# A change to a kernel

A Trainium2 kernel in Tile for eight cores. Each change is traced through the code before it is run; then its result is given, and at the end why.

## The inputs

From the reference program:

~~~python
kernel_name = 'mk_adaln_d1_jaxref_r8_6333e3'
~~~

The reference program's inputs, by name, type and shape, before any split over the cores:

~~~text
L0_attn_x: bfloat16 [16, 256, 128]
L0_attn_W_in: bfloat16 [128, 512]
L0_attn_conv_w: bfloat16 [256, 4]
L0_attn_conv_b: bfloat16 [256]
L0_attn_W_x: bfloat16 [256, 96]
L0_attn_W_dt: bfloat16 [64, 256]
L0_attn_b_dt: bfloat16 [256]
L0_attn_A_log: bfloat16 [256, 16]
L0_attn_D: bfloat16 [256]
L0_attn_W_out: bfloat16 [256, 128]
L0_ffn_Wq: bfloat16 [16, 64, 128]
L0_ffn_Wk: bfloat16 [16, 64, 128]
L0_ffn_Wv: bfloat16 [8, 64, 128]
L0_ffn_Ws: bfloat16 [16, 8, 128]
L0_ffn_Wd: bfloat16 [16, 8, 128]
L0_ffn_Wo: bfloat16 [8, 128, 64]
L0_c: bfloat16 [16, 128]
L0_wmod: bfloat16 [128, 768]
~~~

## The kernel

This version passes the check below.

~~~python
import concourse.bass as bass
from concourse import mybir
F32 = mybir.dt.float32
F16 = mybir.dt.float16
BF16 = mybir.dt.bfloat16
ALU = mybir.AluOpType
AF = mybir.ActivationFunctionType
AX = mybir.AxisListType
_M = ("core_a", "core_b", "hbm")
def input_shard_spec():
    return {"L0_attn_x": (_M, None, None), "L0_c": (_M, None)}
def kernel(tc, ins, outs):
    nc = tc.nc
    V, S, G, T = nc.vector, nc.scalar, nc.gpsimd, nc.tensor
    with (
        tc.sbuf_pool(name="const", bufs=1) as cp,
        tc.sbuf_pool(name="work", bufs=2) as wp,
        tc.psum_pool(name="pmm", bufs=2) as pmm,
        tc.psum_pool(name="pss", bufs=3) as pss,
        tc.psum_pool(name="pso", bufs=2) as pso,
        tc.psum_pool(name="psy", bufs=1) as psy,
    ):
        S.preload_act_table_set("natural_log_exp_and_others")
        def mm(shape, dt=F32):
            return pmm.tile(shape, dt, name="mm", tag="mm")
        def fm(shape, dt=F32):
            return pss.tile(shape, dt, name="fm", tag="fm")
        xt = cp.tile([128, 4, 128], BF16, name="xt")
        for b in range(2):
            nc.sync.dma_start(
                out=xt[:, 2 * b : 2 * b + 2, :], in_=ins["L0_attn_x"][b, :, :].rearrange("(p j) c -> p j c", j=2)
            )
        cT = cp.tile([128, 2], BF16, name="cT")
        S.dma_start(out=cT[:], in_=ins["L0_c"][:, :].rearrange("b c -> c b"))
        wmod = cp.tile([128, 768], BF16, name="wmod")
        S.dma_start(out=wmod[:], in_=ins["L0_wmod"][:, :])
        cwb = wp.tile([128, 256, 4], BF16, name="cwb", tag="PM", bufs=1)
        nc.sync.dma_start(
            out=cwb[:].rearrange("p d j -> p (d j)"),
            in_=ins["L0_attn_conv_w"][:, :].rearrange("(o d) j -> o (d j)", o=1).broadcast_to([128, 1024]),
        )
        win = cp.tile([128, 512], BF16, name="win")
        nc.sync.dma_start(out=win[:], in_=ins["L0_attn_W_in"][:, :])
        vecs = cp.tile([128, 3, 2], BF16, name="vecs")
        for i, n in enumerate(("L0_attn_conv_b", "L0_attn_b_dt", "L0_attn_D")):
            G.dma_start(out=vecs[:, i, :], in_=ins[n][:].rearrange("(k p) -> p k", p=128))
        wx = cp.tile([128, 2, 96], BF16, name="wx")
        nc.sync.dma_start(out=wx[:], in_=ins["L0_attn_W_x"][:, :].rearrange("(k p) n -> p k n", p=128))
        wdt = cp.tile([64, 256], BF16, name="wdt")
        nc.sync.dma_start(out=wdt[:], in_=ins["L0_attn_W_dt"][:, :])
        alog = cp.tile([128, 2, 16], BF16, name="alog")
        nc.sync.dma_start(out=alog[:], in_=ins["L0_attn_A_log"][:, :].rearrange("(k p) n -> p k n", p=128))
        wout = cp.tile([128, 2, 128], BF16, name="wout")
        nc.sync.dma_start(out=wout[:], in_=ins["L0_attn_W_out"][:, :].rearrange("(k p) n -> p k n", p=128))
        wraw = wp.tile([128, 22, 128], BF16, name="wraw", tag="P", bufs=1)
        for base, n, cnt in ((20, "L0_ffn_Ws", 1), (21, "L0_ffn_Wd", 1), (16, "L0_ffn_Wv", 4), (0, "L0_ffn_Wq", 8), (8, "L0_ffn_Wk", 8)):
            nc.sync.dma_start(
                out=wraw[:, base : base + cnt, :],
                in_=ins[n][:, :, :].rearrange("h d c -> (h d) c").rearrange("(k p) c -> p k c", p=128),
            )
        wor = cp.tile([128, 4, 2, 64], BF16, name="wor")
        for a in range(2):
            nc.sync.dma_start(out=wor[:, :, a, :], in_=ins["L0_ffn_Wo"][a * 4 : a * 4 + 4, :, :].rearrange("e f d -> f e d"))
        warm = wp.tile([128, 512], BF16, name="warm", tag="g2", bufs=1)
        V.memset(warm[:], 0.0)
        i32 = cp.tile([128, 128], F32, name="i32")
        G.memset(i32[:], 0.0)
        G.affine_select(out=i32[:], in_=i32[:], compare_op=ALU.not_equal, fill=1.0, base=0, pattern=[[-1, 128]], channel_multiplier=1)
        eps = cp.tile([128, 1], F32, name="eps")
        V.memset(eps[:], 1e-5)
        dabuf = [cp.tile([128, 4, 256], F32, name=f"dab{i}") for i in range(4)]
        hT = [cp.tile([128, 259], F32, name=f"hT{i}") for i in range(2)]
        for t in hT:
            V.memset(t[:, 0:3], 0.0)
        for t in dabuf:
            V.memset(t[:, :, 0:1], 0.0)
        for i in range(5):
            pw = psy.tile([128, 512], F32, name="py", tag="py")
            T.matmul(pw[:], warm[:, 0:128], warm[:], start=True, stop=True)
        def blockmask(t, blk, inner):
            G.memset(t[:], 1.0)
            n = 128 // blk
            G.affine_select(out=t[:], in_=t[:], compare_op=ALU.is_ge, fill=0.0, base=0, pattern=[[-blk, n], [0, inner]], channel_multiplier=1)
            G.affine_select(out=t[:], in_=t[:], compare_op=ALU.is_ge, fill=0.0, base=blk - 1, pattern=[[blk, n], [0, inner]], channel_multiplier=-1)
        def sigmoid_tail(out, tmp, tmp_in=None):
            V.tensor_scalar(tmp, tmp, 1e19, None, ALU.min)
            S.activation(tmp, tmp, AF.Ln, bias=1.0)
            S.activation(out, tmp, AF.Exp, scale=-1.0)
        def ln_stats(src2, tg):
            st = wp.tile([128, 2, 6], F32, name="st", tag="st" + tg)
            mv = wp.tile([128, 2, 2], F32, name="mv", tag="mv" + tg)
            for j in range(2):
                V.bn_stats(st[:, j, :], src2[:, j, :])
            for j in range(2):
                V.bn_aggr(mv[:, j, :], st[:, j, :])
            rs = wp.tile([128, 2], F32, name="rs", tag="rs" + tg)
            S.activation(rs[:], mv[:, :, 1], AF.Ln, bias=eps[:])
            S.activation(rs[:], rs[:], AF.Exp, scale=-0.5)
            return mv, rs
        def ln_T(src2, mv, rs, tg):
            xn = wp.tile([128, 2, 128], F32, name="xn", tag="xn" + tg, bufs=1)
            pt = fm([128, 256])
            for j in range(2):
                V.tensor_scalar(xn[:, j, :], src2[:, j, :], mv[:, j, 0:1], rs[:, j : j + 1], ALU.subtract, ALU.mult)
                T.transpose(pt[:, j * 128 : (j + 1) * 128], xn[:, j, :], i32[:])
            return pt
        st0 = ln_stats(xt[:, 0:2, :], "m")
        sct = cp.tile([128, 2], F32, name="sct")
        sgt = cp.tile([128, 2], F32, name="sgt")
        S.activation(sct[:], cT[:], AF.Exp, scale=-1.0)
        sigmoid_tail(sgt[:], sct[:])
        sc16 = cp.tile([128, 2], F16, name="sc16")
        V.tensor_tensor(sc16[:], sgt[:], cT[:], ALU.mult)
        pm_ = mm([128, 4, 2])
        for i, k in enumerate((0, 1, 3, 4)):
            T.matmul(pm_[:, i, :], wmod[:, k * 128 : (k + 1) * 128], sc16[:], start=True, stop=True)
        modT = cp.tile([128, 4, 2], F32, name="modT")
        pmv = pm_[:].rearrange("p (a s) b -> p s a b", s=2)
        mtv = modT[:].rearrange("p (a s) b -> p s a b", s=2)
        V.tensor_scalar(mtv[:, 1], pmv[:, 1], 1.0, None, ALU.add)
        V.tensor_copy(mtv[:, 0], pmv[:, 0])
        gbc = cp.tile([128, 4, 128], F32, name="gbc")
        def gates_broadcast():
            scB = wp.tile([128, 2, 128], F16, name="scB", tag="mk", bufs=1)
            for b in range(2):
                G.tensor_copy(scB[:, b, :], sc16[:, b : b + 1].broadcast_to([128, 128]))
            pg = fm([128, 4, 128])
            for b in range(2):
                for i, k in enumerate((2, 5)):
                    T.matmul(pg[:, b * 2 + i, :], scB[:, b, :], wmod[:, k * 128 : (k + 1) * 128], start=True, stop=True)
            graw = wp.tile([128, 4, 128], F32, name="graw", tag="gt", bufs=1)
            S.activation(gbc[:], pg[:], AF.Abs)
            V.tensor_scalar(graw[:], pg[:], 0.0, 2.0, ALU.is_ge, ALU.mult)
            V.tensor_scalar(gbc[:], gbc[:], 0.25, None, ALU.max)
            G.tensor_scalar(graw[:], graw[:], 1.0, -1.0, ALU.mult, ALU.add)
            G.tensor_tensor(gbc[:], graw[:], gbc[:], ALU.mult)
        wj = cp.tile([128, 4, 256], F32, name="wj")
        for k, e in ((0, G), (1, V)):
            wj_i = e.tensor_tensor(
                wj[:, :, k * 128 : (k + 1) * 128],
                win[:, k * 128 : (k + 1) * 128].rearrange("p (o d) -> p o d", o=1).broadcast_to([128, 4, 128]),
                cwb[:, k * 128 : (k + 1) * 128, :].rearrange("p d j -> p j d"),
                ALU.mult,
            )
        v32 = cp.tile([128, 3, 2], F32, name="v32")
        G.tensor_copy(v32[:], vecs[:])
        ncb = cp.tile([128, 2], F32, name="ncb")
        G.tensor_scalar(ncb[:], v32[:, 0, :], -1.0, 1.0, ALU.mult, ALU.mult)
        wx32 = cp.tile([128, 2, 96], F32, name="wx32")
        G.tensor_copy(wx32[:], wx[:])
        An = cp.tile([128, 2, 16], F32, name="An")
        S.activation(An[:], alog[:], AF.Exp)
        G.tensor_scalar(An[:], An[:], -1.0, 1.0, ALU.mult, ALU.mult)
        i16 = cp.tile([128, 128], F16, name="i16")
        G.tensor_copy(i16[:], i32[:])
        sel4 = wp.tile([128, 4, 128], F16, name="sel4", tag="sgv", bufs=1)
        G.memset(sel4[64:96], 0.0)
        G.affine_select(out=sel4[64:96], in_=sel4[64:96], compare_op=ALU.not_equal, fill=1.0, base=0, pattern=[[-1, 4], [0, 128]], channel_multiplier=1)
        wr32 = cp.tile([128, 256], F32, name="wr32")
        G.tensor_copy(wr32[:], win[:, 256:512])
        class Mamba:
            def __init__(self, b):
                self.b = b
            def pre(self, st):
                b, h = self.b, hT[self.b]
                pt = ln_T(xt[:, 2 * b : 2 * b + 2, :], *st, "m")
                V.tensor_scalar(h[:, 3:259].rearrange("c (p j) -> c j p", j=2), pt[:].rearrange("c (j p) -> c j p", j=2), modT[:, 1, b : b + 1], modT[:, 0, b : b + 1], ALU.mult, ALU.add)
                tmp = wp.tile([128, 2, 256], F32, name="tmp", bufs=1)
                sg = wp.tile([128, 2, 256], F32, name="sg", bufs=1)
                xs = self.xs = wp.tile([128, 2, 256], F32, name="xs")
                for k in range(2):
                    pc = mm([128, 256])
                    for j in range(4):
                        T.matmul(pc[:], wj[:, j, k * 128 : (k + 1) * 128], h[:, j : j + 256], start=(j == 0), stop=(j == 3))
                    S.activation(tmp[:, k, :], pc[:], AF.Exp, scale=-1.0, bias=ncb[:, k : k + 1])
                    sigmoid_tail(sg[:, k, :], tmp[:, k, :])
                    V.scalar_tensor_tensor(xs[:, k, :], pc[:], v32[:, 0, k : k + 1], sg[:, k, :], ALU.add, ALU.mult)
                px = mm([96, 256])
                for k in range(2):
                    T.matmul(px[:], wx32[:, k, :], xs[:, k, :], start=(k == 0), stop=(k == 1))
                dtr = self.dtr = wp.tile([64, 256], F16, name="dtr")
                S.copy(dtr[:], px[0:64, :])
                bc = wp.tile([128, 256], F16, name="bc")
                V.tensor_copy(bc[64:96, :], px[64:96, :])
                bcd = nc.dram_tensor(f"bcd{b}", [32, 256], F16)
                nc.sync.dma_start(out=bcd[:, :], in_=bc[64:96, :])
                BC = self.BC = wp.tile([128, 32, 256], F16, name="BC")
                for n0, nn in ((4, 4), (16, 4), (8, 8), (20, 12)) if b == 0 else ((0, 16), (16, 16)):
                    nc.sync.dma_start(
                        out=BC[:, n0 : n0 + nn, :], in_=bcd[n0 : n0 + nn, :].rearrange("(o n) t -> o n t", o=1).broadcast_to([128, nn, 256])
                    )
                self.pb = []
                if b == 0:
                    for i in range(2):
                        pb = fm([128, 2, 256])
                        for n in range(2):
                            T.matmul(pb[:, n, :], sel4[64:96, 2 * i + n, :], bc[64:96, :], start=True, stop=True)
                        self.pb.append(pb)
                self.dtt = wp.tile([128, 2, 256], F32, name="dtt")
                self.dx = wp.tile([128, 2, 256], F16, name="dx")
                self.y = wp.tile([128, 2, 256], F32, name="y", bufs=1)
            def dt(self, k):
                dtt, dx = self.dtt, self.dx
                pd = mm([128, 256])
                sp = wp.tile([128, 256], F32, name="sp", bufs=1)
                T.matmul(pd[:], wdt[:, k * 128 : (k + 1) * 128], self.dtr[:], start=True, stop=True)
                S.activation(sp[:], pd[:], AF.Exp, bias=v32[:, 1, k : k + 1])
                V.tensor_scalar(sp[:], sp[:], 1e18, None, ALU.min)
                S.activation(sp[:], sp[:], AF.Ln, bias=1.0)
                V.scalar_tensor_tensor(dtt[:, k, :], pd[:], v32[:, 1, k : k + 1], sp[:], ALU.add, ALU.max)
                V.tensor_tensor(dx[:, k, :], dtt[:, k, :], self.xs[:, k, :], ALU.mult)
            def res(self, k):
                if k == 0:
                    self.sr = wp.tile([128, 2, 256], F32, name="sr", bufs=1)
                pr = mm([128, 256])
                T.matmul(pr[:], wr32[:, k * 128 : (k + 1) * 128], hT[self.b][:, 3:259], start=True, stop=True)
                tmp = wp.tile([128, 256], F32, name="tmp2", bufs=1)
                S.activation(tmp[:], pr[:], AF.Exp, scale=-1.0)
                sigmoid_tail(tmp[:], tmp[:])
                V.tensor_tensor(self.sr[:, k, :], tmp[:], pr[:], ALU.mult)
            def step(self, k, q, dbe, hce):
                b, BC = self.b, self.BC
                if q == 0:
                    self.py = psy.tile([128, 256], F32, name="py", tag="py")
                py = self.py
                da = dabuf[(k * 4 + q) % 4]
                for n in range(4):
                    S.activation(da[:, n, 1:256], self.dtt[:, k, 1:256], AF.Exp, scale=An[:, k, q * 4 + n : q * 4 + n + 1])
                db = wp.tile([128, 4, 256], F16, name="db", bufs=3)
                dxk = self.dx[:, k : k + 1, :]
                if q == 0 and self.pb:
                    for i, pb in enumerate(self.pb):
                        if k == 0:
                            V.tensor_tensor(db[:, 2 * i : 2 * i + 2], dxk.broadcast_to([128, 2, 256]), pb[:], ALU.mult)
                            S.copy(BC[:, 2 * i : 2 * i + 2], pb[:])
                if not (k == 0 and q == 0 and self.pb):
                    dbe.tensor_tensor(db[:], dxk.broadcast_to([128, 4, 256]), BC[:, q * 4 : q * 4 + 4, :], ALU.mult)
                hs = wp.tile([128, 4, 256], F16, name="hs", bufs=3)
                sc = V.tensor_tensor_scan(
                    hs[:].rearrange("p n t -> p (n t)"), da[:].rearrange("p n t -> p (n t)"), db[:].rearrange("p n t -> p (n t)"), 0.0, ALU.mult, ALU.add
                )
                if k == 0 and q == 0:
                    self.first_scan = sc.ins
                hc = wp.tile([128, 4, 256], F16, name="hc", bufs=3)
                hce.tensor_tensor(hc[:], hs[:], BC[:, 16 + q * 4 : 16 + q * 4 + 4, :], ALU.mult)
                for n in range(4):
                    T.matmul(py[:], i16[:], hc[:, n, :], start=(q == 0 and n == 0), stop=(q == 3 and n == 3))
                if q == 3:
                    y = self.y
                    V.scalar_tensor_tensor(y[:, k, :], self.xs[:, k, :], v32[:, 2, k : k + 1], py[:], ALU.mult, ALU.add)
                    (G if k == 0 else V).tensor_tensor(y[:, k, :], y[:, k, :], self.sr[:, k, :], ALU.mult)
            def out(self):
                b, y = self.b, self.y
                po = psy.tile([128, 2, 128], F32, name="py", tag="py")
                for j in range(2):
                    for k in range(2):
                        T.matmul(po[:, j, :], y[:, k, :].rearrange("d (p j) -> d j p", j=2)[:, j], wout32[:, k, :], start=(k == 0), stop=(k == 1))
                x1 = cp.tile([128, 2, 128], F32, name=f"x1_{b}")
                for j in range(2):
                    V.tensor_tensor(x1[:, j], po[:, j], gbc[:, 2 * b, :], ALU.mult)
                    V.tensor_tensor(x1[:, j], x1[:, j], xt[:, 2 * b + j, :], ALU.add)
                return x1
        wT = cp.tile([128, 20, 128], BF16, name="wT")
        wg32 = cp.tile([128, 256], F32, name="wg32")
        woT = cp.tile([128, 4, 128], BF16, name="woT")
        def ffn_weights():
            for g0 in range(0, 20, 4):
                pt = fm([128, 4, 128], BF16)
                for i in range(4):
                    T.transpose(pt[:, i, :], wraw[:, g0 + i, :], ibf[:])
                S.copy(wT[:, g0 : g0 + 4, :], pt[:])
            pt = fm([128, 2, 128], BF16)
            for i in range(2):
                T.transpose(pt[:, i, :], wraw[:, 20 + i, :], ibf[:])
            S.copy(wg32[:], pt[:].rearrange("p a b -> p (a b)"))
            pt = fm([128, 4, 128], BF16)
            for i in range(4):
                T.transpose(pt[:, i, :], wor[:, i].rearrange("p a d -> p (a d)"), ibf[:])
            S.copy(woT[:], pt[:])
        OUT = [cp.tile([128, 2, 128], BF16, name=f"OUT{b}") for b in range(2)]
        RS = cp.tile([128, 4, 16], F32, name="RS")
        def head(t, h):
            return t[(h % 2) * 64 : (h % 2) * 64 + 64, h // 2, :]
        def score(P, h, qT, kT, neg_max=None):
            ps = fm([128, 2, 256])
            for j in range(2):
                T.matmul(ps[:, j, :], head(kT, h)[:, j * 128 : (j + 1) * 128], head(qT, h), start=True, stop=neg_max is None)
                if neg_max is not None:
                    T.matmul(ps[:, j, :], *neg_max(h), start=False, stop=True)
            S.activation(P[:, h], ps[:], AF.Exp, scale=0.125)
        def top2(gt, out):
            n = gt.shape[1]
            m1 = wp.tile([128, n], F32, name="m1")
            bcm = m1[:].rearrange("p (a o) -> p a o", o=1).broadcast_to([128, n, 8])
            g2 = wp.tile([128, n, 8], F32, name="g2", bufs=1)
            V.tensor_reduce(m1[:], gt, AX.X, ALU.max)
            V.tensor_tensor(g2[:], gt, bcm, ALU.is_ge)
            V.scalar_tensor_tensor(g2[:], g2[:], -1e30, gt, ALU.mult, ALU.add)
            V.tensor_reduce(m1[:], g2[:], AX.X, ALU.max)
            V.tensor_tensor(out, gt, bcm, ALU.is_ge)
        class Ffn:
            def __init__(self, b, x1):
                self.b, self.x1 = b, x1
                self.OX = [cp.tile([128, 16, 64], F16, name=f"OX{b}{i}") if b else wp.tile([128, 16, 64], F16, name="OX") for i in range(2)]
            def norm(self):
                b, x1 = self.b, self.x1
                self.h32 = wp.tile([128, 256], F32, name="h32", bufs=1)
                self.h16 = wp.tile([128, 256], F16, name="h16")
                pt = ln_T(x1, *ln_stats(x1, "f"), "f")
                V.tensor_scalar(self.h32[:], pt[:], modT[:, 3, b : b + 1], modT[:, 2, b : b + 1], ALU.mult, ALU.add)
                S.activation(self.h16[:], pt[:], AF.Identity, scale=modT[:, 3, b : b + 1], bias=modT[:, 2, b : b + 1])
            def gates(self):
                h32, h16 = self.h32, self.h16
                pgt = fm([128, 2, 256])
                for j in range(2):
                    T.matmul(pgt[:, j, :], h32[:, j * 128 : (j + 1) * 128], wg32[:], start=True, stop=True)
                gt = self.gt = wp.tile([128, 2, 32, 8], F32, name="gt", bufs=1)
                for s in range(2):
                    S.copy(gt[:, s].rearrange("p (j h) e -> p j (h e)", j=2), pgt[:, :, s * 128 : (s + 1) * 128])
                PM = self.PM = wp.tile([128, 2, 8, 80], F16, name="PM", bufs=1)
                for j in range(2):
                    pv = fm([128, 8, 64])
                    T.matmul(
                        pv[:].rearrange("p e d -> p (e d)"), h16[:, j * 128 : (j + 1) * 128], wT[:, 16:20, :].rearrange("p a b -> p (a b)"), start=True, stop=True
                    )
                    S.copy(PM[:, j, :, 0:64], pv[:])
            def mix(self):
                gt = self.gt
                self.mk = wp.tile([128, 32, 8], F32, name="mk", bufs=1)
                self.sgv = wp.tile([128, 32, 8], F32, name="sgv", bufs=1)
                S.activation(self.sgv[:], gt[:, 0], AF.Exp, scale=-1.0)
                sigmoid_tail(self.sgv[:], self.sgv[:])
                top2(gt[:, 0], self.mk[:])
            def bounce1(self):
                b, PM = self.b, self.PM
                pmd = nc.dram_tensor(f"pmd{b}", [16, 128, 80], F16)
                for j in range(2):
                    V.tensor_tensor(
                        PM[:, j, :, 64:80].rearrange("p e h -> p h e"), self.sgv[:, j * 16 : j * 16 + 16], self.mk[:, j * 16 : j * 16 + 16], ALU.mult
                    )
                nc.sync.dma_start(
                    out=pmd[:, :, :].rearrange("g (t e) k -> (g t) (e k)", t=16).rearrange("(j p) k -> p j k", p=128),
                    in_=PM[:].rearrange("p j e k -> p j (e k)"),
                )
                self.PMX = wp.tile([128, 16, 80], F16, name="PMX", bufs=1)
                nc.sync.dma_start(out=self.PMX[:], in_=pmd[:, :, :].rearrange("g p k -> p g k"))
            def vtile(self):
                self.VB = wp.tile([128, 2, 16, 65], F16, name="VB")
                G.memset(self.VB[:, :, :, 64:65], 1.0)
            def values_bounce(self):
                b, PMX, VB = self.b, self.PMX, self.VB
                vd = nc.dram_tensor(f"vd{b}", [32, 128, 64], F16)
                Vst = wp.tile([128, 32, 64], F16, name="Vst", bufs=1)
                for g0 in range(0, 16, 4):
                    L = wp.tile([128, 4, 16, 16], F16, name="L", tag="O", bufs=2)
                    G.tensor_tensor(
                        L[:],
                        PMX[:, g0 : g0 + 4, 64:80].rearrange("p g (o h) -> p g o h", o=1).broadcast_to([128, 4, 16, 16]),
                        d16[:].rearrange("p (o t) h -> p o t h", o=1).broadcast_to([128, 4, 16, 16]),
                        ALU.mult,
                    )
                    pv = pso.tile([128, 8, 64], F32, name="po", tag="po")
                    for g in range(4):
                        for hf in range(2):
                            T.matmul(
                                pv[:, g * 2 + hf, :],
                                L[:, g, hf * 8 : hf * 8 + 8, :].rearrange("p a b -> p (a b)"),
                                PMX[:, g0 + g, 0:64],
                                start=True,
                                stop=True,
                            )
                    S.copy(Vst[:, g0 * 2 : g0 * 2 + 8, :], pv[:])
                    if g0 % 8 == 4:
                        j = g0 // 8
                        nc.sync.dma_start(out=vd[j * 16 : j * 16 + 16, :, :].rearrange("g p d -> p g d"), in_=Vst[:, j * 16 : j * 16 + 16])
                        nc.sync.dma_start(
                            out=VB[:, j, :, 0:64], in_=vd[j * 16 : (j + 1) * 16, :, :].rearrange("g (t h) d -> (g t) h d", t=8)
                        )
            def mix_pairs(self):
                self.M2 = wp.tile([128, 2, 8, 16, 2], F16, name="M2", bufs=1)
                for j in range(2):
                    for r in range(2):
                        V.tensor_tensor(
                            self.M2[:, j, :, :, r].rearrange("p e h -> p h e"), self.sgv[:, j * 16 : j * 16 + 16], self.mk[:, j * 16 : j * 16 + 16], ALU.mult
                        )
            def values_direct(self, j):
                pv = [pso.tile([128, 8, 64], F32, name="po", tag="po") for _ in range(2)]
                for n, e in enumerate((6, 0, 1, 2, 7, 3, 4, 5)):
                    tmp = wp.tile([128, 16, 64], F16, name="db" if e >= 6 else "hc", bufs=3)
                    (G if e >= 6 else V).tensor_tensor(
                        tmp[:].rearrange("p h (d r) -> p h d r", r=2),
                        self.M2[:, j, e, :, :].rearrange("p h (o r) -> p h o r", o=1).broadcast_to([128, 16, 32, 2]),
                        self.PM[:, j, e : e + 1, 0:64].rearrange("p o (d r) -> p o d r", r=2).broadcast_to([128, 16, 32, 2]),
                        ALU.mult,
                    )
                    for hf in range(2):
                        T.matmul(pv[hf][:], i16[:], tmp[:, hf * 8 : hf * 8 + 8, :], start=(n == 0), stop=(n == 7))
                for hf in range(2):
                    S.copy(self.VB[:, j, hf * 8 : hf * 8 + 8, 0:64], pv[hf][:])
            def qk(self, *p0s):
                if 0 in p0s:
                    self.qT = wp.tile([128, 8, 256], F16, name="qT")
                    self.kT = wp.tile([128, 8, 256], F16, name="kT")
                    self.P = wp.tile([128, 16, 2, 256], BF16, name="P", tag="P", bufs=1)
                for p0 in p0s:
                    for base, dst in ((0, self.qT), (8, self.kT)):
                        pq = fm([128, 2, 256])
                        for i in range(2):
                            T.matmul(pq[:, i, :], wT[:, base + p0 + i, :], self.h16[:], start=True, stop=True)
                        if base == 0:
                            S.copy(dst[:, p0 : p0 + 2, :], pq[:])
                        else:
                            V.tensor_copy(dst[:, p0 : p0 + 2, :], pq[:])
            def scores(self, h0, h1):
                for h in range(h0, h1):
                    score(self.P, h, self.qT, self.kT)
            def out_masks(self):
                b = self.b
                MO = wp.tile([128, 32, 8], F16, name="MO", bufs=1)
                top2(self.gt[:, 1], MO[:])
                mod_ = nc.dram_tensor(f"mod{b}", [32, 128, 8], F16)
                nc.sync.dma_start(
                    out=mod_[:, :, :].rearrange("g (t h) e -> (g t) (h e)", t=8).rearrange("(j p) k -> p j k", p=128),
                    in_=MO[:].rearrange("p (j h) e -> p j (h e)", j=2),
                )
                MX = wp.tile([128, 32, 8], F16, name="MX", bufs=1)
                nc.sync.dma_start(out=MX[:], in_=mod_[:, :, :].rearrange("g p e -> p g e"))
                self.BD = [wp.tile([128, 16, 8, 8], F16, name="BD", bufs=4) for _ in range(2)]
                for i in range(2):
                    G.tensor_tensor(
                        self.BD[i][:],
                        MX[:, i * 16 : i * 16 + 16, :].rearrange("p g (o e) -> p g o e", o=1).broadcast_to([128, 16, 8, 8]),
                        d8[:].rearrange("p (o t) e -> p o t e", o=1).broadcast_to([128, 16, 8, 8]),
                        ALU.mult,
                    )
            def attend(self, i, main=True):
                b, P, VB = self.b, self.P, self.VB
                od = nc.dram_tensor(f"od{b}{i}{main}", [16, 128, 64], F16)
                ri = wp.tile([128, 16], F32, name="ri")
                O = wp.tile([128, 16, 64], F16, name="O", tag="O", bufs=2)
                for h0, nh in ((0, 6), (6, 5), (11, 5)):
                    po = pso.tile([128, nh, 65], F32, name="po", tag="po")
                    for h in range(nh):
                        for j in range(2):
                            T.matmul(po[:, h, :], P[:, h0 + h, j, i * 128 : (i + 1) * 128], VB[:, j, h0 + h, :], start=(j == 0), stop=(j == 1))
                    V.reciprocal(ri[:, h0 : h0 + nh], po[:, :, 64])
                    V.tensor_tensor(
                        O[:, h0 : h0 + nh, :], po[:, :, 0:64], ri[:, h0 : h0 + nh].rearrange("p (h o) -> p h o", o=1).broadcast_to([128, nh, 64]), ALU.mult
                    )
                    if main:
                        S.copy(RS[:, 2 * b + i, h0 : h0 + nh], po[:, :, 64])
                nc.sync.dma_start(out=od[:, :, :].rearrange("g (t h) d -> (g t) (h d)", t=8), in_=O[:].rearrange("p h d -> p (h d)"))
                nc.sync.dma_start(out=self.OX[i][:], in_=od[:, :, :].rearrange("g p d -> p g d"))
            def fin(self, i):
                b, OX, BD = self.b, self.OX[i], self.BD[i]
                pgx = mm([128, 16, 8, 4])
                for g in range(16):
                    for eh in range(2):
                        T.matmul(pgx[eh * 64 : eh * 64 + 64, g], OX[:, g, :], BD[:, g, :, eh * 4 : eh * 4 + 4], start=True, stop=True)
                GT = wp.tile([128, 4, 128], F16, name="GT")
                S.copy(GT[:].rearrange("p e t -> p t e"), pgx[:].rearrange("p g t e -> p (g t) e"))
                pf = mm([128, 128])
                for e in range(4):
                    T.matmul(pf[:], GT[:, e, :], woT[:, e, :], start=(e == 0), stop=(e == 3))
                of = wp.tile([128, 128], F32, name="of")
                V.tensor_tensor(of[:], pf[:], gbc[:, 2 * b + 1, :], ALU.mult)
                V.tensor_tensor(OUT[b][:, i, :], of[:], self.x1[:, i, :], ALU.add)
        def attend_true_max(f):
            qT, kT = f.qT, f.kT
            sel = wp.tile([16, 16, 128], F16, name="sel", bufs=1)
            G.memset(sel[:], 0.0)
            G.affine_select(out=sel[:], in_=sel[:], compare_op=ALU.not_equal, fill=1.0, base=0, pattern=[[-1, 16], [0, 128]], channel_multiplier=1)
            M = wp.tile([128, 2, 16], F32, name="M", bufs=1)
            for h in range(16):
                ps = fm([128, 2, 256])
                for i in range(2):
                    T.matmul(ps[:, i, :], head(qT, h)[:, i * 128 : (i + 1) * 128], head(kT, h), start=True, stop=True)
                V.tensor_reduce(M[:, :, h], ps[:], AX.X, ALU.max)
            pn = fm([16, 256])
            for i in range(2):
                T.transpose(pn[:, i * 128 : (i + 1) * 128], M[:, i, :], i32[:])
            NM = wp.tile([16, 256], BF16, name="NM", bufs=1)
            S.activation(NM[:], pn[:], AF.Copy, scale=-1.0)
            f.P = wp.tile([128, 16, 2, 256], BF16, name="P", tag="P", bufs=1)
            for h in range(16):
                score(f.P, h, qT, kT, lambda h: (sel[:, h, :], NM[:]))
            for i in range(2):
                f.attend(i, False)
        m0, m1_ = Mamba(0), Mamba(1)
        m0.pre(st0)
        m0.dt(0)
        m0.step(0, 0, G, V)
        m0.dt(1)
        m0.step(0, 1, G, V)
        ibf = cp.tile([128, 128], BF16, name="ibf")
        G.tensor_copy(ibf[:], i32[:])
        wout32 = cp.tile([128, 2, 128], F32, name="wout32")
        G.tensor_copy(wout32[:], wout[:])
        m0.res(0)
        m0.step(0, 2, G, V)
        with tc.issue_after(m0.first_scan):
            st1 = ln_stats(xt[:, 2:4, :], "m")
            m0.res(1)
            m0.step(0, 3, G, V)
            m1_.pre(st1)
            m0.step(1, 0, G, V)
            gates_broadcast()
        m0.step(1, 1, G, V)
        m1_.dt(0)
        d16 = cp.tile([128, 16, 16], F16, name="d16")
        blockmask(d16, 8, 16)
        d8 = cp.tile([128, 8, 8], F16, name="d8")
        blockmask(d8, 16, 8)
        m0.step(1, 2, G, V)
        ffn_weights()
        m0.step(1, 3, V, V)
        x1a = m0.out()
        m1_.dt(1)
        m1_.res(0)
        m1_.res(1)
        f0 = Ffn(0, x1a)
        f0.vtile()
        pieces = [
            [f0.norm],
            [f0.gates, f0.mix],
            [f0.bounce1, lambda: f0.qk(0, 2)],
            [lambda: f0.qk(4, 6), f0.out_masks],
            [f0.values_bounce, lambda: f0.scores(0, 8)],
            [lambda: f0.scores(8, 16)],
            [lambda: f0.attend(0)],
            [lambda: f0.attend(1)],
        ]
        for k in range(2):
            for q in range(4):
                m1_.step(k, q, G, V)
                for piece in pieces[k * 4 + q]:
                    piece()
        x1b = m1_.out()
        f0.fin(0)
        f0.fin(1)
        f1 = Ffn(1, x1b)
        f1.vtile()
        f1.norm()
        f1.gates()
        f1.mix()
        f1.mix_pairs()
        f1.qk(0, 2)
        f1.values_direct(0)
        f1.scores(0, 4)
        f1.qk(4, 6)
        f1.scores(4, 10)
        f1.values_direct(1)
        f1.scores(10, 16)
        f1.out_masks()
        f1.attend(0)
        f1.attend(1)
        ok = cp.tile([128, 2], F32, name="ok")
        lim = cp.tile([128, 2], F32, name="lim")
        V.tensor_reduce(lim[:, 0:1], RS[:].rearrange("p k h -> p (k h)"), AX.X, ALU.min)
        V.tensor_reduce(lim[:, 1:2], RS[:].rearrange("p k h -> p (k h)"), AX.X, ALU.max)
        V.tensor_scalar(ok[:, 0:1], lim[:, 0:1], 1e-30, None, ALU.is_ge)
        V.tensor_scalar(ok[:, 1:2], lim[:, 1:2], 1e30, None, ALU.is_le)
        V.tensor_tensor(ok[:, 0:1], ok[:, 0:1], ok[:, 1:2], ALU.mult)
        ones = cp.tile([128, 1], F32, name="ones")
        G.memset(ones[:], 1.0)
        pk = fm([1, 1])
        T.matmul(pk[:], ok[:, 0:1], ones[:], start=True, stop=True)
        bad = cp.tile([1, 1], mybir.dt.int32, name="bad")
        V.tensor_scalar(bad[:], pk[:], 127.5, None, ALU.is_lt)
        bad_r = nc.values_load(bad[0:1, 0:1], min_val=0, max_val=1)
        with tc.If(bad_r > 0):
            attend_true_max(f0)
            f0.fin(0)
            f0.fin(1)
            attend_true_max(f1)
        every = wp.tile([128, 2, 8, 256], BF16, name="every", tag="BC")
        def gather(b):
            with tc.collective(replica_groups=[list(range(8))], shared_outs=[every[:, b]], sems=1) as cc:
                (recv,) = cc.sems
                cc.remote_dma_broadcast_einops(every[:, b], OUT[b][:].rearrange("p j f -> p (j f)"), remote_sem=recv, repeat="R p f -> S p R f")
                cc.wait_inc(recv, 16, acquire=[every[:, b]])
            nc.sync.dma_start(
                out=outs[0][:, :, :].rearrange("(r b) (p j) f -> b p r (j f)", b=2, j=2)[b], in_=every[:, b]
            )
        gather(0)
        f1.fin(0)
        f1.fin(1)
        gather(1)
~~~

## The check

Each version is built for the chip and then run in the instruction-level simulator with its race detector on. The run must end, and the outputs must be finite and agree with the reference within bounds. A version can fail by a data race, a semaphore race, a deadlock, NaN or inf, wrong values, a read of memory that it has not written, or a refusal by the build. The simulator fills memory that was never written with NaN and refuses most reads of bytes that still belong to an earlier tile. Tile gives a tile its slot at its first write; tiles of one tag take their slots in the order in which the code first writes them, while other ready work may be reordered; a deadlock over slots is found when the kernel is built.

## Change 1, to the kernel above

~~~diff
--- before.py
+++ after.py
@@ -74,19 +74,21 @@
             V.memset(t[:, 0:3], 0.0)
         for t in dabuf:
             V.memset(t[:, :, 0:1], 0.0)
-        for i in range(5):
-            pw = psy.tile([128, 512], F32, name="py", tag="py")
-            T.matmul(pw[:], warm[:, 0:128], warm[:], start=True, stop=True)
+        def spin(pool, rhs, n):
+            pw = pool([128, 512])
+            for _ in range(n):
+                T.matmul(pw[:], warm[:, 0:128], rhs, start=True, stop=True)
+        spin(mm, warm[:], 9)
         def blockmask(t, blk, inner):
             G.memset(t[:], 1.0)
             n = 128 // blk
             G.affine_select(out=t[:], in_=t[:], compare_op=ALU.is_ge, fill=0.0, base=0, pattern=[[-blk, n], [0, inner]], channel_multiplier=1)
             G.affine_select(out=t[:], in_=t[:], compare_op=ALU.is_ge, fill=0.0, base=blk - 1, pattern=[[blk, n], [0, inner]], channel_multiplier=-1)
-        def sigmoid_tail(out, tmp, tmp_in=None):
-            V.tensor_scalar(tmp, tmp, 1e19, None, ALU.min)
+        def sigmoid_tail(out, tmp, e=V):
+            e.tensor_scalar(tmp, tmp, 1e19, 0.0, ALU.min, ALU.max)
             S.activation(tmp, tmp, AF.Ln, bias=1.0)
             S.activation(out, tmp, AF.Exp, scale=-1.0)
-        def ln_stats(src2, tg):
+        def ln_stats(src2, tg, e):
             st = wp.tile([128, 2, 6], F32, name="st", tag="st" + tg)
             mv = wp.tile([128, 2, 2], F32, name="mv", tag="mv" + tg)
             for j in range(2):
@@ -94,8 +96,11 @@
             for j in range(2):
                 V.bn_aggr(mv[:, j, :], st[:, j, :])
             rs = wp.tile([128, 2], F32, name="rs", tag="rs" + tg)
-            S.activation(rs[:], mv[:, :, 1], AF.Ln, bias=eps[:])
-            S.activation(rs[:], rs[:], AF.Exp, scale=-0.5)
+            if e is G:
+                G.tensor_scalar(rs[:], mv[:, :, 1], 1e-5, -0.5, ALU.add, ALU.pow)
+            else:
+                S.activation(rs[:], mv[:, :, 1], AF.Ln, bias=eps[:])
+                S.activation(rs[:], rs[:], AF.Exp, scale=-0.5)
             return mv, rs
         def ln_T(src2, mv, rs, tg):
             xn = wp.tile([128, 2, 128], F32, name="xn", tag="xn" + tg, bufs=1)
@@ -104,7 +109,7 @@
                 V.tensor_scalar(xn[:, j, :], src2[:, j, :], mv[:, j, 0:1], rs[:, j : j + 1], ALU.subtract, ALU.mult)
                 T.transpose(pt[:, j * 128 : (j + 1) * 128], xn[:, j, :], i32[:])
             return pt
-        st0 = ln_stats(xt[:, 0:2, :], "m")
+        st0 = ln_stats(xt[:, 0:2, :], "m", G)
         sct = cp.tile([128, 2], F32, name="sct")
         sgt = cp.tile([128, 2], F32, name="sgt")
         S.activation(sct[:], cT[:], AF.Exp, scale=-1.0)
@@ -135,13 +140,14 @@
             G.tensor_scalar(graw[:], graw[:], 1.0, -1.0, ALU.mult, ALU.add)
             G.tensor_tensor(gbc[:], graw[:], gbc[:], ALU.mult)
         wj = cp.tile([128, 4, 256], F32, name="wj")
-        for k, e in ((0, G), (1, V)):
-            wj_i = e.tensor_tensor(
+        def conv_weights(k, e):
+            e.tensor_tensor(
                 wj[:, :, k * 128 : (k + 1) * 128],
                 win[:, k * 128 : (k + 1) * 128].rearrange("p (o d) -> p o d", o=1).broadcast_to([128, 4, 128]),
                 cwb[:, k * 128 : (k + 1) * 128, :].rearrange("p d j -> p j d"),
                 ALU.mult,
             )
+        conv_weights(0, G)
         v32 = cp.tile([128, 3, 2], F32, name="v32")
         G.tensor_copy(v32[:], vecs[:])
         ncb = cp.tile([128, 2], F32, name="ncb")
@@ -164,7 +170,10 @@
             def pre(self, st):
                 b, h = self.b, hT[self.b]
                 pt = ln_T(xt[:, 2 * b : 2 * b + 2, :], *st, "m")
-                V.tensor_scalar(h[:, 3:259].rearrange("c (p j) -> c j p", j=2), pt[:].rearrange("c (j p) -> c j p", j=2), modT[:, 1, b : b + 1], modT[:, 0, b : b + 1], ALU.mult, ALU.add)
+                hop = V.tensor_scalar(h[:, 3:259].rearrange("c (p j) -> c j p", j=2), pt[:].rearrange("c (j p) -> c j p", j=2), modT[:, 1, b : b + 1], modT[:, 0, b : b + 1], ALU.mult, ALU.add)
+                if b == 0:
+                    with tc.issue_after(hop.ins):
+                        conv_weights(1, V)
                 tmp = wp.tile([128, 2, 256], F32, name="tmp", bufs=1)
                 sg = wp.tile([128, 2, 256], F32, name="sg", bufs=1)
                 xs = self.xs = wp.tile([128, 2, 256], F32, name="xs")
@@ -173,7 +182,7 @@
                     for j in range(4):
                         T.matmul(pc[:], wj[:, j, k * 128 : (k + 1) * 128], h[:, j : j + 256], start=(j == 0), stop=(j == 3))
                     S.activation(tmp[:, k, :], pc[:], AF.Exp, scale=-1.0, bias=ncb[:, k : k + 1])
-                    sigmoid_tail(sg[:, k, :], tmp[:, k, :])
+                    sigmoid_tail(sg[:, k, :], tmp[:, k, :], V if b == 0 else G)
                     V.scalar_tensor_tensor(xs[:, k, :], pc[:], v32[:, 0, k : k + 1], sg[:, k, :], ALU.add, ALU.mult)
                 px = mm([96, 256])
                 for k in range(2):
@@ -205,7 +214,7 @@
                 sp = wp.tile([128, 256], F32, name="sp", bufs=1)
                 T.matmul(pd[:], wdt[:, k * 128 : (k + 1) * 128], self.dtr[:], start=True, stop=True)
                 S.activation(sp[:], pd[:], AF.Exp, bias=v32[:, 1, k : k + 1])
-                V.tensor_scalar(sp[:], sp[:], 1e18, None, ALU.min)
+                (V if self.b == 0 else G).tensor_scalar(sp[:], sp[:], 1e18, 0.0, ALU.min, ALU.max)
                 S.activation(sp[:], sp[:], AF.Ln, bias=1.0)
                 V.scalar_tensor_tensor(dtt[:, k, :], pd[:], v32[:, 1, k : k + 1], sp[:], ALU.add, ALU.max)
                 V.tensor_tensor(dx[:, k, :], dtt[:, k, :], self.xs[:, k, :], ALU.mult)
@@ -216,7 +225,7 @@
                 T.matmul(pr[:], wr32[:, k * 128 : (k + 1) * 128], hT[self.b][:, 3:259], start=True, stop=True)
                 tmp = wp.tile([128, 256], F32, name="tmp2", bufs=1)
                 S.activation(tmp[:], pr[:], AF.Exp, scale=-1.0)
-                sigmoid_tail(tmp[:], tmp[:])
+                sigmoid_tail(tmp[:], tmp[:], G)
                 V.tensor_tensor(self.sr[:, k, :], tmp[:], pr[:], ALU.mult)
             def step(self, k, q, dbe, hce):
                 b, BC = self.b, self.BC
@@ -256,9 +265,8 @@
                     for k in range(2):
                         T.matmul(po[:, j, :], y[:, k, :].rearrange("d (p j) -> d j p", j=2)[:, j], wout32[:, k, :], start=(k == 0), stop=(k == 1))
                 x1 = cp.tile([128, 2, 128], F32, name=f"x1_{b}")
-                for j in range(2):
-                    V.tensor_tensor(x1[:, j], po[:, j], gbc[:, 2 * b, :], ALU.mult)
-                    V.tensor_tensor(x1[:, j], x1[:, j], xt[:, 2 * b + j, :], ALU.add)
+                V.tensor_tensor(x1[:], po[:], gbc[:, 2 * b : 2 * b + 1, :].broadcast_to([128, 2, 128]), ALU.mult)
+                V.tensor_tensor(x1[:], x1[:], xt[:, 2 * b : 2 * b + 2, :], ALU.add)
                 return x1
         wT = cp.tile([128, 20, 128], BF16, name="wT")
         wg32 = cp.tile([128, 256], F32, name="wg32")
@@ -306,7 +314,7 @@
                 b, x1 = self.b, self.x1
                 self.h32 = wp.tile([128, 256], F32, name="h32", bufs=1)
                 self.h16 = wp.tile([128, 256], F16, name="h16")
-                pt = ln_T(x1, *ln_stats(x1, "f"), "f")
+                pt = ln_T(x1, *ln_stats(x1, "f", G if b else S), "f")
                 V.tensor_scalar(self.h32[:], pt[:], modT[:, 3, b : b + 1], modT[:, 2, b : b + 1], ALU.mult, ALU.add)
                 S.activation(self.h16[:], pt[:], AF.Identity, scale=modT[:, 3, b : b + 1], bias=modT[:, 2, b : b + 1])
             def gates(self):
@@ -386,7 +394,7 @@
             def values_direct(self, j):
                 pv = [pso.tile([128, 8, 64], F32, name="po", tag="po") for _ in range(2)]
                 for n, e in enumerate((6, 0, 1, 2, 7, 3, 4, 5)):
-                    tmp = wp.tile([128, 16, 64], F16, name="db" if e >= 6 else "hc", bufs=3)
+                    tmp = wp.tile([128, 16, 64], F16, name="db" if e >= 6 else ("hc", "hs")[e % 2], bufs=3)
                     (G if e >= 6 else V).tensor_tensor(
                         tmp[:].rearrange("p h (d r) -> p h d r", r=2),
                         self.M2[:, j, e, :, :].rearrange("p h (o r) -> p h o r", o=1).broadcast_to([128, 16, 32, 2]),
@@ -496,26 +504,26 @@
         G.tensor_copy(ibf[:], i32[:])
         wout32 = cp.tile([128, 2, 128], F32, name="wout32")
         G.tensor_copy(wout32[:], wout[:])
-        m0.res(0)
-        m0.step(0, 2, G, V)
         with tc.issue_after(m0.first_scan):
-            st1 = ln_stats(xt[:, 2:4, :], "m")
+            st1 = ln_stats(xt[:, 2:4, :], "m", S)
+            m1_.pre(st1)
+            m0.step(0, 2, G, V)
+            m0.res(0)
+            m0.step(0, 3, G, V)
             m0.res(1)
-            m0.step(0, 3, G, V)
-            m1_.pre(st1)
-            m0.step(1, 0, G, V)
+            m1_.dt(0)
+            m0.step(1, 0, G, G)
             gates_broadcast()
-        m0.step(1, 1, G, V)
-        m1_.dt(0)
+        m0.step(1, 1, G, G)
+        m1_.dt(1)
         d16 = cp.tile([128, 16, 16], F16, name="d16")
         blockmask(d16, 8, 16)
         d8 = cp.tile([128, 8, 8], F16, name="d8")
         blockmask(d8, 16, 8)
         m0.step(1, 2, G, V)
         ffn_weights()
-        m0.step(1, 3, V, V)
+        m0.step(1, 3, G, V)
         x1a = m0.out()
-        m1_.dt(1)
         m1_.res(0)
         m1_.res(1)
         f0 = Ffn(0, x1a)
@@ -524,11 +532,11 @@
             [f0.norm],
             [f0.gates, f0.mix],
             [f0.bounce1, lambda: f0.qk(0, 2)],
-            [lambda: f0.qk(4, 6), f0.out_masks],
-            [f0.values_bounce, lambda: f0.scores(0, 8)],
-            [lambda: f0.scores(8, 16)],
-            [lambda: f0.attend(0)],
-            [lambda: f0.attend(1)],
+            [f0.out_masks],
+            [f0.values_bounce],
+            [lambda: f0.qk(4, 6)],
+            [lambda: f0.scores(0, 4)],
+            [],
         ]
         for k in range(2):
             for q in range(4):
@@ -536,15 +544,16 @@
                 for piece in pieces[k * 4 + q]:
                     piece()
         x1b = m1_.out()
-        f0.fin(0)
-        f0.fin(1)
         f1 = Ffn(1, x1b)
         f1.vtile()
         f1.norm()
         f1.gates()
+        f0.scores(4, 16)
         f1.mix()
         f1.mix_pairs()
         f1.qk(0, 2)
+        f0.attend(0)
+        f0.attend(1)
         f1.values_direct(0)
         f1.scores(0, 4)
         f1.qk(4, 6)
@@ -552,8 +561,12 @@
         f1.values_direct(1)
         f1.scores(10, 16)
         f1.out_masks()
+        f0.fin(0)
+        f0.fin(1)
         f1.attend(0)
         f1.attend(1)
+        f1.fin(0)
+        f1.fin(1)
         ok = cp.tile([128, 2], F32, name="ok")
         lim = cp.tile([128, 2], F32, name="lim")
         V.tensor_reduce(lim[:, 0:1], RS[:].rearrange("p k h -> p (k h)"), AX.X, ALU.min)
@@ -573,6 +586,8 @@
             f0.fin(0)
             f0.fin(1)
             attend_true_max(f1)
+            f1.fin(0)
+            f1.fin(1)
         every = wp.tile([128, 2, 8, 256], BF16, name="every", tag="BC")
         def gather(b):
             with tc.collective(replica_groups=[list(range(8))], shared_outs=[every[:, b]], sems=1) as cc:
@@ -583,6 +598,4 @@
                 out=outs[0][:, :, :].rearrange("(r b) (p j) f -> b p r (j f)", b=2, j=2)[b], in_=every[:, b]
             )
         gather(0)
-        f1.fin(0)
-        f1.fin(1)
         gather(1)
~~~

### Trace

1. The hunks in order.
- Warm-up: five `py` tiles become one `mm` tile written nine times.
- `sigmoid_tail`: gains an engine argument and a second op, `max 0.0`.
- `ln_stats`: gains an engine argument; with G, one `add, pow` replaces Ln/Exp. `st0` uses G.
- `wj`: split into `conv_weights(0, G)` and `conv_weights(1, V)`, the latter after `hop`.
- Clamps in `pre`, `dt`, `res`: move to G for some calls.
- `out`: the per-j loop of two ops becomes two [128,2,128] ops on `po`, `gbc`, `xt`.
- `norm`: G or S for the statistics.
- `values_direct`: `tmp` uses tag `hs` as well as `hc`, `db`.
- Mamba order: `m1_.pre` moves before `m0.step(0,2)`; `res` and `dt` move; some `hc` multiplies go to G.
- Ffn order: f0 scores, attends and fins move later; `f1.fin` moves before the If and is repeated inside it.

2. Warm-up. `pw = pool([128, 512])` is 512 fp32, 2048 bytes, one bank. Trips 0, 4 and 8 each write it with `start=True, stop=True` from `warm`, which `V.memset` fills. Nobody reads it. The next `mm` tile is `pm_`, and `pmm` has two slots. All nine writes are on TensorE, whose matmuls complete in program order by the Trainium skill's PSUM page, so no second engine meets that bank.

3. `sigmoid_tail`. Does `max 0.0` change a value? `tmp` comes from `AF.Exp` and is nonnegative, so only the upper clamp acts, and Ln(1+1e19) is about 43.7. Can G reach the operand? `tmp[:, k, :]`, `tmp2` and `sp` are SBUF tiles, written by S from PSUM first. The PSUM operands `pc`, `pd` and `pr` stay with S and V. The page's ban on GpSimd in PSUM is therefore respected.

4. `ln_stats` with G: `(var + 1e-5) ** -0.5` equals exp(-0.5 ln(var + eps)). It reads `mv[:, :, 1]`, shape [128,2] with step 2, written by both `bn_aggr` calls, and writes `rs` [128,2]. All are F32 in SBUF. The Trainium skill does not say whether `pow` exists on GpSimd. Nothing printed forbids it; this remains a small uncertainty. The `S` calls keep the Ln/Exp lines and `eps`.

5. `conv_weights(1, V)` writes `wj[:, :, 128:256]` from `win` and `cwb`, both DMA loaded. It is traced in `m0.pre` before the k=0 and k=1 conv matmuls. `hop` is a V instruction and the added edge points from a V write to it; `hop` needs `pt` and `modT`, never `wj`, so no cycle forms. `m1_.pre` skips the block by `if b == 0` and reads the finished `wj`. The closure `conv_weights` is defined before the call.

6. `cwb` shares tag `PM` with `bufs=1`. Its last reader is this V multiply; the next first write is in `f0.gates`, much later in the code. That order is kept.

7. Mamba reorder: does the `bufs=1` tag `y` hang? `m1_.pre` now calls `wp.tile` for `m1_.y` before `m0.y` has been written. A slot is given at first write: `m0.y` is first written in `m0.step(0,3)`, `m1_.y` in `m1_.step(0,3)`, after `m0.out()` has read `m0.y`. So the order of the calls does not matter.

8. `sr`, `bufs=1`: `m0.res(0)` allocates it and precedes `m0.step(0,3)`, which reads `sr[:, 0]`; `m0.res(1)` precedes `m0.step(1,3)`. `m1_.res(0)` comes after `m0.out`. `tmp`, `sg` and `sp` are single buffers, consumed inside their own calls. `xs`, `dtt`, `dx`, `dtr`, `bc` and `BC` have two slots for two instances, so `m1_.dt(0)` and `m1_.dt(1)` during m0 steps disturb nothing.

9. PSUM in that stretch. `m0.py` is open over q=0..3 while `m1_.pre` runs; `pre` uses `mm` and `fm` only. `fm` has three slots: two `pb` tiles, read in `m0.step(0,0)`, and then `pt` of m1. `mm` tiles `pc`, `px`, `pd`, `pr` are each evacuated before two further ones are needed. In `dt`, V waits for Ln on S, which waits for the clamp on G, which waits for Exp on S; this is a chain, not a loop.

10. `step(1,0,G,G)` and `step(1,1,G,G)`: `hc = hs * BC` is F16 in SBUF, legal for G. `hs` and `hc` have three slots. `m0.step(1,3,G,V)` has `db` on G likewise. `dabuf[(k*4+q)%4]` still cycles 0..3, with column 0 left zero.

11. `out`: `gbc[:, 2*b:2*b+1, :]` is [128,1,128], broadcast to [128,2,128], the same values as `gbc[:, 2*b, :]` for each j. Only `po` is in PSUM; the second add takes `x1` and `xt[:, 2b:2b+2]`, both SBUF. `gates_broadcast` runs before `m0.out`.

12. `values_direct`: e=0,2,4 take `hc`, e=1,3,5 take `hs`. The tile is 16*64*2 = 2048 bytes; `hs` is 4*256*2 = 2048 bytes, so no slot grows. Both tags have `bufs=3`, matching the steps.

13. Ffn scores. `f0.scores(0,4)` needs head rows h//2 = 0,1, from `qk(0,2)`; `scores(4,16)` needs up to 7, and `qk(4,6)` has run in piece 5. `qT` and `kT` have two slots, so f1's copies do not evict f0's.

14. Tag `P`, `bufs=1`: does `f1.qk(0,2)` overwrite f0's P? It only calls `tile()`; f1's first P write is in `f1.scores(0,4)`, after `f0.attend(0)` and `f0.attend(1)` read f0's P.

15. Other f0 data kept longer: `VB` has two slots. `OX` of f0 has two work slots and f1 uses `cp`. `BD` has `bufs=4`, two per instance, so `f1.out_masks` before `f0.fin` is harmless. `gt`, `PM`, `mk`, `sgv` of f0 are last read in `mix`, `bounce1` and `out_masks`, before `f1.gates` and `f1.mix`. `h16` of f0 is last read in piece 5.

16. `po` slots: attends of f0 take three each in turn and finish before `values_direct(0)` writes its pair. Tag `O` has two slots, rotated in code order.

17. The tail. `f1.fin` before the If uses `OX`, `BD` and `x1b`, all written. When `bad` is set, `attend_true_max(f1)` rewrites `OX` and the new `f1.fin` calls rewrite `OUT[1]`, so the fallback still reaches the gather. `fin` creates no DRAM name, and `attend` has `main` in its name. Both gathers follow every `OUT` write.

18. Weighing: no certain fault was met. The riskiest new access is f1's P slot against f0's deferred attends, closed by `f0.attend(1)` preceding `f1.scores(0, 4)`; `m1_.y` is closed by slot at first write. The residue is `ALU.pow` on GpSimd. The forecast is a pass.

Verdict before the run: it passes the check (chance of passing: 86 in 100).

### Result

The version was refused by the build.

~~~text
AssertionError: tensor_scalar on nc.gpsimd: op0=add and op1=pow must each be one of bypass, add, subtract, mult, max, min, is_equal, is_gt, is_ge, is_le, is_lt, the Pool engine's TENSOR_SCALAR op set (neuron-cc: NCC_IXCG966 "Instruction engine check failed (Pool)"; a bit-vector op pair is a Vector-engine-only form there, NCC_IBIR766). not_equal and the bit-vector ops run on nc.vector.tensor_scalar; divide, pow, mod and abs_max on neither engine's tensor_scalar
~~~

## Trying a fix

The message refuses `tensor_scalar on nc.gpsimd` with `op0=add and op1=pow`: `pow` is outside the Pool set, and by the message's last clause VectorE's `tensor_scalar` refuses it too. The only line with this pair is the one the change added under `if e is G:` in `ln_stats`. It is first built by `st0 = ln_stats(xt[:, 0:2, :], "m", G)`; `f1.norm()` would reach it again through `G if b else S`. Step 4 had left this operation open. The repair must supply (var + 1e-5) ** -0.5 without `pow` in a `tensor_scalar`, and changing the engine to V would not do. The Ln/Exp pair with `eps` computes it, so it becomes unconditional in the helper, which mends both callers. The other new G `tensor_scalar` lines use only `min` and `max`, both listed.

~~~diff
--- before.py
+++ after.py
@@ -97,9 +97,6 @@
                 V.bn_aggr(mv[:, j, :], st[:, j, :])
             rs = wp.tile([128, 2], F32, name="rs", tag="rs" + tg)
-            if e is G:
-                G.tensor_scalar(rs[:], mv[:, :, 1], 1e-5, -0.5, ALU.add, ALU.pow)
-            else:
-                S.activation(rs[:], mv[:, :, 1], AF.Ln, bias=eps[:])
-                S.activation(rs[:], rs[:], AF.Exp, scale=-0.5)
+            S.activation(rs[:], mv[:, :, 1], AF.Ln, bias=eps[:])
+            S.activation(rs[:], rs[:], AF.Exp, scale=-0.5)
             return mv, rs
         def ln_T(src2, mv, rs, tg):
~~~

No `pow` remains, and the Ln/Exp pair on S is the one that passed before the change. It adds no tile and no byte of space; `eps` is filled before `st0`. The argument `e` stays unused, which is harmless. The remaining risk is a second fault hidden by the early refusal, in the moved Mamba steps, the single `P` slot or the two adjacent gathers. Recounting slot order at first write shows none, so a pass is likely. Chance of passing: 85 in 100.

The patched version passed the check.

The run confirms that without the `pow` line the version builds and passes; the patched version was not run on a chip. The patch cures the fault and adds no order. It gives up the one-instruction statistics on GpSimd, so `e` in `ln_stats` is now unused, while the moved clamps and the new step order stay. The two call sites that pass G are another place to mend.

## Why change 1 failed

What decides the case is an op set kept per instruction and per engine: both ops of a GpSimd `tensor_scalar` have to be in it. The rule comes from the build's message. Before the change the kernel had no such line: every caller of `ln_stats` took the reciprocal square root on ScalarE with Ln and Exp.

On a chip. The build refuses this version, so no program exists and nothing reaches a chip.

The trace in hindsight. Step 4 went wrong. It checked shape, dtype and memory, then let "Nothing printed forbids it" carry the op itself. Step 18 named `ALU.pow` on GpSimd as the residue, but ranked it below slot orders that were already closed.

The code gave a hint, though no proof: in the passing kernel every `G.tensor_scalar` uses only `mult` and `add`. `ALU.pow` occurs nowhere in that kernel, so it needed support of its own. Knowledge of the Pool op set would have settled it.

The `ALU.min, ALU.max` clamps of step 3 were also new forms on GpSimd, and the patched version keeps them and passes. The passing run also bears out the slot orders of steps 7 to 9 and 14.

To carry over. When a change moves arithmetic to another engine or introduces an ALU op, check each op, op0 and op1 separately, against that engine's set for that instruction, in addition to operand memory and dtype. An op that the kernel has never used on that engine stays open until something supports it.
